# A change to a kernel

A Trainium2 kernel in raw Bass. Each change is traced through the code before it is run; then its result is given, and at the end why.

## The inputs

The reference program's inputs, by name, type and shape:

~~~text
x: float32 [12500, 64]
src: int32 [212500]
dst: int32 [212500]
edge_attr_32: float32 [212500, 32]
edge_type_200: int32 [212500]
L0_gnn_r: float32 [200, 64]
L0_gnn_W: float32 [64, 64]
L1_gnn_W1: float32 [64, 160]
L1_gnn_b1: float32 [64]
L1_gnn_W2: float32 [64, 64]
L1_gnn_b2: float32 [64]
L1_gnn_w_ih: float32 [192, 64]
L1_gnn_w_hh: float32 [192, 64]
L1_gnn_b_ih: float32 [192]
L1_gnn_b_hh: float32 [192]
L2_gnn_W1: float32 [64, 128]
L2_gnn_b1: float32 [128]
L2_gnn_W2: float32 [128, 64]
L2_gnn_b2: float32 [64]
L2_gnn_eps: float32 [1]
L3_gnn_W_l: float32 [64, 64]
L3_gnn_b_l: float32 [64]
L3_gnn_W_r: float32 [64, 64]
~~~

## The kernel

This version passes the check below. Parts that the changes do not touch are left out, as marked.

~~~python
from contextlib import ExitStack
import concourse.bass as bass
from concourse import mybir
ALU = mybir.AluOpType
ACT = mybir.ActivationFunctionType
AX_X = mybir.AxisListType.X
F32 = mybir.dt.float32
BF16 = mybir.dt.bfloat16
I32 = mybir.dt.int32
P = 128
N_NODES = 12500
N_EDGES = 212500
F = 64
EDGE_F = 32
HID = 128
J = 104
NP = J * P
JG = 4
GN = JG * P
GROUPS = J // JG
CHUNKS = 4
JC = J // CHUNKS
# ... lines 23 to 30 left out
PARTS = 2
PACK = P
BASE_MAX = NP - P
EPS = 1e-5
RING = 4
# ... lines 36 to 39 left out
def need(eng, sem, value):
    if not (isinstance(value, int) and value <= 0):
        eng.wait_ge(sem, value)
def first_then_loop(eng, n):
    yield 0
    with eng.Fori(1, n) as i:
        yield i
def gnn_kernel(nc, x_in, src_steps, src_cols, dst_cols, edge_t, w0bd, w1ab, w1c, w2b, wgate, bih, bhh,
               w21, b21, w22, b22, eps_in, wl3, wr3b, out):
    with ExitStack() as ctx:
        def sb(c, name, shape, dt=F32):
            return c.enter_context(nc.sbuf_tensor(name, shape, dt))
        def psum(c, name, shape, dt=F32):
            return c.enter_context(nc.psum_tensor(name, shape, dt))
        def lasting_sem(name):
            return ctx.enter_context(nc.semaphore(name))
        stage_sems = []
        def sem(name):
            stage_sems.append(nc.alloc_semaphore(name=name))
            return stage_sems[-1]
# ... lines 60 to 64 left out
        a_tab = nc.dram_tensor("a_tab", [NP, F], F32).ap()
        b_tab = nc.dram_tensor("b_tab", [NP, F], F32).ap()
        h2_tab = nc.dram_tensor("h2_tab", [NP, F], F32).ap()
        h3_tab = nc.dram_tensor("h3_tab", [NP, F], F32).ap()
        parts = [nc.dram_tensor(f"part{k}", [NP + P, F], F32).ap() for k in range(PARTS)]
        cnt_tab = nc.dram_tensor("cnt_tab", [J, P], F32).ap()
        def by_node(tab):
            return tab[0:NP, :].rearrange("(j p) f -> p j f", p=P)
        x_nm = sb(ctx, "x_nm", [P, J, F])
        h_nm = sb(ctx, "h_nm", [P, J, F])
        acc_t = sb(ctx, "acc_t", [P, NP])
# ... lines 76 to 80 left out
        dinv = sb(ctx, "dinv", [P, J])
        rcnt = sb(ctx, "rcnt", [P, J])
# ... lines 83 to 86 left out
        ident = sb(ctx, "ident", [P, P])
# ... lines 88 to 93 left out
        w0_sb = sb(ctx, "w0_sb", [P, P])
        w1ab_sb = sb(ctx, "w1ab_sb", [P, 2 * P])
# ... lines 96 to 98 left out
        bg_sb = sb(ctx, "bg_sb", [P, 4 * F])
        w21_sb = sb(ctx, "w21_sb", [F, HID])
        b21_sb = sb(ctx, "b21_sb", [HID, 1])
        w22_sb = sb(ctx, "w22_sb", [HID, F])
        b22_sb = sb(ctx, "b22_sb", [P, F])
        eps1 = sb(ctx, "eps1", [P, 1])
        wl3_sb = sb(ctx, "wl3_sb", [F, F])
        wr3_sb = sb(ctx, "wr3_sb", [F + 1, F])
        passed = lasting_sem("passed")
        def hold(eng, semaphore, value):
            if not (isinstance(value, int) and value <= 0):
                eng.wait_ge(semaphore, value)
                eng.sem_inc(passed, 1)
        slot_done = [[lasting_sem(f"slot_done{b}_{k}") for k in range(K)] for b in range(2)]
# ... lines 113 to 168 stand in the diff
        with ExitStack() as ph:
            norm = Norm(ph, 0, dinv)
            cols_i = sb(ph, "cols_i", [P, 2, TILES], I32)
            hi_b = sb(ph, "hi_b", [P, TILES], BF16)
            one_lo = sb(ph, "one_lo", [P, 2, P, K], BF16)
            one_hi = sb(ph, "one_hi", [P, 2, J, K], BF16)
            iota_k = sb(ph, "iota_k", [P, P, K], BF16)
            iota_i = sb(ph, "iota_i", [P, P], I32)
            pidx_i = sb(ph, "pidx_i", [P, 1], I32)
            zero_b = sb(ph, "zero_b", [P, J], BF16)
            bias_i = sb(ph, "bias_i", [P, 3 * F])
            range_p = sb(ph, "range_p", [P, 2, SUPERS])
            range_c = sb(ph, "range_c", [HALF, 2, 4])
            more_i = sb(ph, "more_i", [HALF, 2, 2], I32)
            rows = sb(ph, "rows", [1, 5, SUPERS])
            deg = sb(ph, "deg", [P, 3, J])
            ps_deg = psum(ph, "ps_deg", [P, 512])
            ps_t = psum(ph, "ps_t", [P, 4, P])
            ps_b = psum(ph, "ps_b", [P, 3, 2 * P])
            ids_in, x_loaded, w_loaded, biases_in = sem("ids_in"), sem("x_loaded"), sem("w_loaded"), sem("biases_in")
            iotas, zeros_ready, zeroed, idents = sem("iotas"), sem("zeros_ready"), sem("zeroed"), sem("idents")
            prep = sem("prep")
            ranges_ready, ranges_turned, range_cols, ranges_spread = (
                sem("ranges_ready"), sem("ranges_turned"), sem("range_cols"), sem("ranges_spread"))
            los, his, counted = sem("los"), sem("his"), sem("counted")
            zero_ready, codes_ready, deg_ready, deg_rooted = (
                sem("zero_ready"), sem("codes_ready"), sem("deg_ready"), sem("deg_rooted"))
            with nc.Block() as block:
                @block.sync
                def _(sp):
                    sp.dma_start(cols_i[:, 0, :], src_cols).then_inc(ids_in, 16)
                    sp.dma_start(cols_i[:, 1, :], dst_cols).then_inc(ids_in, 16)
                    sp.dma_start(x_nm[:, :, :], by_node(x_in)).then_inc(x_loaded, 16)
                    sp.wait_ge(zeros_ready, 1)
                    for k in range(PARTS):
                        sp.dma_start(parts[k].rearrange("(p j) f -> p (j f)", p=P),
                                     acc_t[:, 0:(J + 1) * F]).then_inc(zeroed, 16)
                    norm.store(sp, u_tab, 0)
                    sp.wait_ge(zeroed, 16 * PARTS)
                @block.gpsimd
                def _(pool):
                    pool.iota(iota_i[:, :], [[1, P]], base=0, channel_multiplier=0).then_inc(iotas, 1)
                    pool.iota(pidx_i[:, :], [[1, 1]], base=0, channel_multiplier=1).then_inc(iotas, 1)
                    pool.memset(zero_b[:, :], 0.0).then_inc(zero_ready, 1)
                    pool.memset(zero_t[:, :], 0.0).then_inc(zero_ready, 1)
                    pool.memset(acc_t[:, 0:(J + 1) * F], 0.0).then_inc(zeros_ready, 1)
                @block.scalar
                def _(act):
                    loads = ((w0_sb, w0bd), (w1ab_sb, w1ab), (w1c_sb, w1c), (w2_sb, w2b), (wg_sb, wgate),
                             (w21_sb, w21), (b21_sb, b21), (w22_sb, w22), (wl3_sb, wl3), (wr3_sb, wr3b))
                    for tile, source in loads:
                        act.dma_start(tile[:, :], source).then_inc(w_loaded, 16)
                    act.dma_start(b22_sb[:, :], b22.to_broadcast([P, F])).then_inc(w_loaded, 16)
                    act.dma_start(bias_i[:, :], bih.to_broadcast([P, 3 * F])).then_inc(biases_in, 16)
                    act.dma_start(bg_sb[:, 0:2 * F], bhh[:, 0:2 * F].to_broadcast([P, 2 * F])).then_inc(biases_in, 16)
                    act.dma_start(bg_sb[:, 3 * F:4 * F], bhh[:, 2 * F:3 * F].to_broadcast([P, F])).then_inc(biases_in, 16)
                    act.dma_start(eps1[:, :], eps_in.to_broadcast([P, 1])).then_inc(biases_in, 16)
                    act.wait_ge(w_loaded, 16 * (len(loads) + 1))
                    act.wait_ge(deg_ready, 1)
                    nc.scalar.activation(deg[:, 2, :], deg[:, 0, :], ACT.Sqrt).then_inc(deg_rooted, 1)
                    norm.activation(act)
                @block.vector
                def _(dve):
                    n = 0
                    def step(ins):
                        nonlocal n
                        n += 1
                        ins.then_inc(prep, 1)
# ... lines 237 to 268 left out
                    dve.tensor_reduce(range_p[:, 0, :], by_step, AX_X, ALU.min).then_inc(ranges_ready, 1)
                    dve.tensor_reduce(range_p[:, 1, :], by_step, AX_X, ALU.max).then_inc(ranges_ready, 1)
# ... lines 271 to 363 left out
        def before(eng, s):
# ... lines 365 to 369 left out
        with ExitStack() as ph:
# ... lines 371 to 387 left out
            win_in = [sem(f"l0_win_in{b}") for b in range(2)]
            win_x, rel_f, rel_ready, dst_spread, src_spread = (
                sem(f"l0_{n}") for n in ("win_x", "rel_f", "rel_ready", "dst_spread", "src_spread"))
            hot_ready, same_ready, dup_ready, ndup_ready, small, at_ready = (
                sem(f"l0_{n}") for n in ("hot_ready", "same_ready", "dup_ready", "ndup_ready", "small", "at_ready"))
            earlier_set = sem("l0_earlier_set")
            relx_ready, dstx_spread, hotx_ready, msgx_done = (
                sem(f"l0_{n}") for n in ("relx_ready", "dstx_spread", "hotx_ready", "msgx_done"))
            msg_main, msg_done, msg_copied, tot_done, tot_copied = (
                sem(f"l0_{n}") for n in ("msg_main", "msg_done", "msg_copied", "tot_done", "tot_copied"))
            with nc.Block() as block:
                @block.sync
                def _(sp):
                    for i in first_then_loop(sp, HALF):
                        for b in range(2):
                            s = 2 * i + b
                            base, more = window_parts(i, b, sp)
                            hold(sp, msg_done, s - 1)
                            sp.dma_start(u_win[:, b, :], u_tab[bass.ds(base, P), :]).then_inc(win_in[b], 16)
                            with sp.If(more > 0):
                                seen = before(sp, s)
                                with sp.Fori(0, more) as w:
                                    hold(sp, msg_main, s + 1)
                                    hold(sp, msgx_done, seen + w + 1)
                                    sp.dma_start(u_win[:, b, :],
                                                 u_tab[bass.ds(further(sp, base, w), P), :]).then_inc(win_x, 16)
                                    hold(sp, win_x, (seen + w + 1) * 16)
                @block.vector
                def _(dve):
# ... lines 417 to 425 left out
                    for i in first_then_loop(dve, HALF):
                        for b in range(2):
# ... lines 428 to 442 left out
                            dve.tensor_tensor(dup[:, :, :], same[:, b, :, :],
                                              ps_earlier[:, 0:1, :].to_broadcast([P, K, P]), ALU.mult).then_inc(dup_ready, 1)
                            need(dve, small, s)
                            dve.wait_ge(dup_ready, s + 1)
                            dve.tensor_reduce(ndup[:, 0, :], dup[:, :, :], AX_X, ALU.add).then_inc(ndup_ready, 1)
                            need(dve, at_ready, s)
                            dve.wait_ge(ndup_ready, s + 1)
                            dve.scalar_tensor_tensor(out=ndup[:, 1, :], in0=ndup[:, 0, :], scalar=0.0,
                                                     in1=spare[:, tiles], op0=ALU.is_gt, op1=ALU.mult).then_inc(small, 1)
                            for k in range(K - PARTS, K):
                                need(dve, slot_done[b][k], 16 * i)
                            dve.wait_ge(small, s + 1)
                            dve.tensor_tensor(row_at[:, b, :], ndup[:, 1, :], srcf[:, tiles], ALU.add).then_inc(at_ready, 1)
# ... lines 456 to 473 left out
                def _(pe):
# ... lines 475 to 497 left out
                    for i in first_then_loop(pe, HALF):
                        for b in range(2):
                            s = 2 * i + b
                            word = pe.value_load(meta[0:1, bass.ds(s, 1)], min_val=0, max_val=BASE_MAX * PACK + PACK - 1)
                            more = word % PACK
                            if not (isinstance(s, int) and s == 0):
# ... lines 504 to 511 left out
                            with pe.If(more > 0):
                                seen = before(pe, s)
                                with pe.Fori(0, more) as w:
                                    hold(pe, relx_ready, seen + w + 1)
                                    for k in range(K):
                                        last = pe.matmul(ps_dst[:, k, :], relxb[:, k:k + 1].to_broadcast([P, P]),
# ... lines 518 to 530 left out
                def _(act):
                    def copy_total(b, s, i_of):
                        act.wait_ge(tot_done, s + 1)
                        for k in range(K - PARTS, K):
                            hold(act, slot_done[b][k], 16 * i_of)
                        nc.scalar.activation(total[:, b, :, :], ps_tot[:, :, :], ACT.Copy).then_inc(tot_copied, 1)
                    for i in first_then_loop(act, HALF):
                        for b in range(2):
                            s = 2 * i + b
                            if not (isinstance(s, int) and s == 0):
# ... lines 541 to 543 left out
                            nc.scalar.activation(msg[:, b, :, :], ps_msg[:, b, :, :], ACT.Copy).then_inc(msg_copied, 1)
                    copy_total(1, SUPERS - 1, HALF - 1)
                @block.gpsimd
                def _(pool):
                    for i in first_then_loop(pool, HALF):
                        for b in range(2):
                            s = 2 * i + b
                            hold(pool, at_ready, s + 1)
                            hold(pool, tot_copied, s + 1)
                            for k in range(K):
                                if k >= PARTS:
                                    hold(pool, slot_done[b][k - PARTS], 16 * i + 16)
                                else:
                                    hold(pool, slot_done[1 - b][k + K - PARTS], 16 * i + (16 if b else 0))
                                pool.indirect_dma_start(
                                    parts[k % PARTS][:, :], bass.IndirectOffsetOnAxis(ap=row_at[:, b, k:k + 1], axis=0),
                                    total[:, b, k, :], None, compute_op=ALU.add).then_inc(slot_done[b][k], 16)
                    for b in range(2):
                        for k in range(K):
# ... lines 563 to 706 stand in the diff
                    s = RING * i + r
                    hold(sp, landed[r], LANDED * i)
                    sp.dma_start(idx[:, r, :], src_steps[bass.ds(s, 1), :, :].rearrange("s p k -> p (s k)")
                                 ).then_inc(idx_in[r], 16)
        def gather_rows(pool, idx, idx_in, table, dest, landed, used):
            for i in first_then_loop(pool, TURNS):
                for r in range(RING):
                    s = RING * i + r
                    hold(pool, used, s - RING + 1)
                    hold(pool, idx_in[r], 16 * i + 16)
                    for k in range(K):
                        pool.indirect_dma_start(
                            dest[:, r, k, :], None, table[:, :],
                            bass.IndirectOffsetOnAxis(ap=idx[:, r, k:k + 1], axis=0)).then_inc(landed[r], 16)
        end_stage()
        with ExitStack() as ph:
# ... lines 723 to 734 left out
            ps_dst = psum(ph, "ps_dst1", [P, K, P])
            ps_pre = psum(ph, "ps_pre", [P, 2, K, F])
            ps_seg = psum(ph, "ps_seg1", [P, 2, 4, P])
            ps_iota = psum(ph, "ps_iota1", [P, 4, P])
            idx_in, win_in, edge_in, landed = ([sem(f"l1_{n}{r}") for r in range(RING)]
                                               for n in ("idx_in", "win_in", "edge_in", "landed"))
            iota_set, cleared, ones_ready, win_x, rel_f, rel_ready, dst_spread, hot_t_ready, hot_ready = (
                sem(f"l1_{n}") for n in ("iota_set", "cleared", "ones_ready", "win_x", "rel_f", "rel_ready", "dst_spread",
                                         "hot_t_ready", "hot_ready"))
            relx_ready, dstx_spread, hotx_ready, prex_done, segx_hot, segx_done = (
                sem(f"l1_{n}") for n in ("relx_ready", "dstx_spread", "hotx_ready", "prex_done", "segx_hot", "segx_done"))
            pre_main, pre_done, pre_added, act_ready, seg_main, acc_done = (
                sem(f"l1_{n}") for n in ("pre_main", "pre_done", "pre_added", "act_ready", "seg_main", "acc_done"))
            with nc.Block() as block:
                @block.sync
                def _(sp):
                    for i in first_then_loop(sp, TURNS):
                        for r in range(RING):
# ... lines 753 to 755 left out
                            sp.dma_start(idx[:, r, :], src_steps[bass.ds(s, 1), :, :].rearrange("s p k -> p (s k)")
                                         ).then_inc(idx_in[r], 16)
                            hold(sp, pre_done, s - RING + 1)
                            sp.dma_start(edge[:, r, :], edge_t[:, bass.ds(s * ST, ST)]).then_inc(edge_in[r], 16)
                            sp.dma_start(b_win[:, r, :], b_tab[bass.ds(base, P), :]).then_inc(win_in[r], 16)
                            with sp.If(more > 0):
                                seen = before(sp, s)
                                with sp.Fori(0, more) as w:
                                    hold(sp, pre_main, s + 1)
                                    hold(sp, prex_done, seen + w + 1)
                                    sp.dma_start(b_win[:, r, :],
                                                 b_tab[bass.ds(further(sp, base, w), P), :]).then_inc(win_x, 16)
                                    hold(sp, win_x, (seen + w + 1) * 16)
                @block.gpsimd
                def _(pool):
                    gather_rows(pool, idx, idx_in, a_tab, a_rows, landed, pre_added)
                @block.vector
                def _(dve):
                    def one_hots(b, offsets):
                        return dve.tensor_tensor(hot[:, b, :, :], ps_iota[:, 0:1, :].to_broadcast([P, K, P]),
                                                 offsets[:, :, None].to_broadcast([P, K, P]), ALU.is_equal)
                    dve.tensor_copy(ps_iota[:, 0, :], iotab[:, :]).then_inc(iota_set, 1)
                    dve.memset(acc_t[:, :], 0.0).then_inc(cleared, 1)
# ... lines 779 to 788 left out
                    def accumulate(b, s, base):
                        cols = acc_t[0:F + 1, bass.ds(base, P)]
                        need(dve, acc_done, s)
                        dve.wait_ge(seg_main, s + 1)
                        dve.tensor_tensor(cols, cols, ps_seg[0:F + 1, b, 0, :], ALU.add).then_inc(acc_done, 1)
# ... lines 794 to 810 left out
                    for i in first_then_loop(dve, TURNS):
                        for r in range(RING):
# ... lines 813 to 850 left out
                            dve.tensor_tensor(pre[:, b, :, :], ps_pre[:, b, :, :], a_rows[:, r, :, :],
                                              ALU.add).then_inc(pre_added, 1)
# ... lines 853 to 929 left out
                def _(act):
                    act.wait_ge(ones_ready, 1)
                    for i in first_then_loop(act, TURNS):
                        for r in range(RING):
                            s = RING * i + r
                            b = r % 2
                            hold(act, pre_added, s + 1)
                            nc.scalar.activation(act_rows[:, b, :, 0:F], pre[:, b, :, :], ACT.Relu).then_inc(act_ready, 1)
        end_stage()
        with ExitStack() as ph:
            c5 = ExitStack()
            h_st = sb(c5, "h_st5", [P, 2, JG, F])
# ... lines 942 to 953 left out
            cnt_out, cnt_back, cnt_turned, cnt_copied, cnt_max = (
                sem(f"n2_{n}") for n in ("cnt_out", "cnt_back", "cnt_turned", "cnt_copied", "cnt_max"))
            acc_staged, staged, ha_done, ha_copied, g_done, g_biased, rz_ready, rh, pre_n, n_ready, d1, d2, d3, x_done = (
                sem(f"n2_{n}") for n in ("acc_staged", "staged", "ha_done", "ha_copied", "g_done", "g_biased", "rz_ready", "rh",
                                         "pre_n", "n_ready", "d1", "d2", "d3", "x_done"))
            with nc.Block() as block:
                @block.sync
                def _(sp):
                    sp.dma_start(cnt_tab.rearrange("(a j) p -> a (j p)", a=1), acc_t[F:F + 1, :]).then_inc(cnt_out, 16)
                    sp.wait_ge(cnt_out, 16)
                    sp.dma_start(cnt_j[:, :], cnt_tab).then_inc(cnt_back, 16)
                    sp.wait_ge(cnt_back, 16)
                @block.gpsimd
                def _(pool):
                    def blend(b, g):
                        cols = bass.ds(g * JG, JG)
# ... lines 970 to 1031 left out
                def _(dve):
# ... lines 1033 to 1036 left out
                    def finish(b, g):
                        cols = bass.ds(g * JG, JG)
# ... lines 1039 to 1062 left out
            norm = Norm(ph, 2, smalls_before=9 * CHUNKS)
            with nc.Block() as block:
                @block.vector
                def _(dve):
                    norm.vector(dve)
                @block.scalar
                def _(act):
                    norm.activation(act)
                @block.sync
                def _(sp):
                    norm.store(sp, h2_tab, 1)
        def edge_sums(layer, table):
            with ExitStack() as ph:
                idx = sb(ph, f"idx{layer}", [P, RING, K], I32)
                rows_of = sb(ph, f"h_rows{layer}", [P, RING, K, F])
# ... lines 1078 to 1086 left out
                with nc.Block() as block:
                    @block.sync
                    def _(sp):
                        load_indices(sp, idx, idx_in, landed)
                    @block.gpsimd
                    def _(pool):
                        gather_rows(pool, idx, idx_in, table, rows_of, landed, seg_done)
                    @block.vector
                    def _(dve):
# ... lines 1096 to 1102 left out
                        for i in first_then_loop(dve, TURNS):
                            for r in range(RING):
# ... lines 1105 to 1113 left out
                                cols = acc_t[0:F, bass.ds(base, P)]
# ... lines 1115 to 1156 left out
        with ExitStack() as ph:
            c6 = ExitStack()
            h_st = sb(c6, "h_st6", [P, 2, JG, F])
            z_t = sb(c6, "z_t", [F, 2, GN])
            hid = sb(c6, "hid", [HID, 2, GN])
            upd = sb(c6, "upd6", [P, 2, JG, F])
            ps_h = psum(c6, "ps_h6", [F, 2, GN])
            ps_hid = psum(c6, "ps_hid", [HID, 2, GN])
            ps_out = psum(c6, "ps_out6", [P, 2, 8, F])
            staged, turned, z_ready, hid_done, hid_ready, out_ready, upd_ready, x_done = (
                sem(f"n3_{n}") for n in ("staged", "turned", "z_ready", "hid_done", "hid_ready", "out_ready",
                                         "upd_ready", "x_done"))
            with nc.Block() as block:
                @block.gpsimd
                def _(pool):
                    for i in first_then_loop(pool, GROUPS // 2):
                        for b in range(2):
                            g = 2 * i + b
                            hold(pool, turned, g - 1)
                            pool.tensor_copy(h_st[:, b, :, :], h_nm[:, bass.ds(g * JG, JG), :]).then_inc(staged, 1)
                @block.tensor
                def _(pe):
                    def turn(b, g):
# ... lines 1180 to 1202 left out
                def _(act):
                    for i in first_then_loop(act, GROUPS // 2):
                        for b in range(2):
                            g = 2 * i + b
                            act.wait_ge(hid_done, g + 1)
                            need(act, out_ready, g - 1)
                            nc.scalar.activation(hid[:, b, :], ps_hid[:, b, :], ACT.Relu,
                                                 bias=b21_sb[:, 0:1]).then_inc(hid_ready, 1)
                @block.vector
                def _(dve):
                    def finish(b, g):
                        cols = bass.ds(g * JG, JG)
# ... lines 1215 to 1232 left out
            norm = Norm(ph, 3, smalls_before=13 * CHUNKS)
            with nc.Block() as block:
                @block.vector
                def _(dve):
                    norm.vector(dve)
                @block.scalar
                def _(act):
                    norm.activation(act)
                @block.sync
                def _(sp):
                    norm.store(sp, h3_tab, 2)
# ... lines 1244 to 1246 left out
        with ExitStack() as ph:
            h_st = sb(ph, "h_st7", [P, 2, JG, F])
            acc_st = sb(ph, "acc_st", [F, 2, GN])
            h_t = sb(ph, "h_t7", [F + 1, 2, GN])
# ... lines 1251 to 1254 left out
            ones_set, staged, acc_staged, turned, h_t_ready, l_done, r_done, meaned, summed, x_done, stored = (
                sem(f"n4_{n}") for n in ("ones_set", "staged", "acc_staged", "turned", "h_t_ready", "l_done", "r_done",
                                         "meaned", "summed", "x_done", "stored"))
            with nc.Block() as block:
                @block.gpsimd
                def _(pool):
                    for i in first_then_loop(pool, GROUPS // 2):
                        for b in range(2):
                            g = 2 * i + b
                            hold(pool, turned, g - 1)
                            pool.tensor_copy(h_st[:, b, :, :], h_nm[:, bass.ds(g * JG, JG), :]).then_inc(staged, 1)
                            hold(pool, l_done, g - 1)
                            pool.tensor_copy(acc_st[:, b, :], acc_t[0:F, bass.ds(g * GN, GN)]).then_inc(acc_staged, 1)
# ... lines 1268 to 1291 left out
                def _(act):
                    for i in first_then_loop(act, GROUPS // 2):
                        for b in range(2):
                            g = 2 * i + b
                            act.wait_ge(turned, g + 1)
                            need(act, r_done, g - 1)
                            nc.scalar.activation(h_t[0:F, b, :], ps_h[:, b, :], ACT.Copy).then_inc(h_t_ready, 1)
                @block.vector
                def _(dve):
                    dve.memset(h_t[F:F + 1, :, :], 1.0).then_inc(ones_set, 1)
                    for i in first_then_loop(dve, GROUPS // 2):
                        for b in range(2):
                            g = 2 * i + b
                            cols = bass.ds(g * JG, JG)
# ... lines 1306 to 1317 left out
                def _(sp):
                    for c in range(2):
                        cc = slice(c * (J // 2), (c + 1) * (J // 2))
                        sp.wait_ge(x_done, (c + 1) * GROUPS // 2)
                        sp.dma_start(by_node(out)[:, cc, :], x_nm[:, cc, :]).then_inc(stored, 16)
                    sp.wait_ge(stored, 32)
# ... lines 1324 to 1380 left out
~~~

## The check

Each version is built for the chip and then run in the instruction-level simulator with its race detector on. The run must end, and the outputs must be finite and agree with the reference within bounds. A version can fail by a data race, a semaphore race, a deadlock, NaN or inf, wrong values, a read of memory that it has not written, or a refusal by the build. The simulator fills memory that was never written with NaN and refuses most reads of bytes that still belong to an earlier tile.

## Change 1, to the kernel above

~~~diff
--- before.py
+++ after.py
@@ -113,56 +113,58 @@
         (centered, squared, var_ready, rooted, normed, table_stored, ln_small) = (
             lasting_sem(n) for n in ("centered", "squared", "var_ready", "rooted", "normed", "table_stored", "ln_small"))
         class Norm:
-            def __init__(self, c, turn, scale=None, smalls_before=0):
+            def __init__(self, c, turn, scale=None, smalls_before=0, bounds=None):
                 self.sq = sb(c, f"sq_{turn}", [P, J, F])
                 self.st = sb(c, f"st_{turn}", [P, 5, J])
                 self.scale = scale
                 self.chunks_before = turn * CHUNKS
-                self.smalls_before = smalls_before
+                self.smalls = smalls_before
+                bounds = bounds or [c * JC for c in range(CHUNKS + 1)]
+                self.chunks = [slice(bounds[c], bounds[c + 1]) for c in range(CHUNKS)]
+            def small(self, dve, ins):
+                ins.then_inc(ln_small, 1)
+                self.smalls += 1
+                dve.wait_ge(ln_small, self.smalls)
+            def center(self, dve, c):
+                st, cc = self.st, self.chunks[c]
+                width = cc.stop - cc.start
+                self.small(dve, dve.tensor_reduce(st[:, 0, cc], x_nm[:, cc, :], AX_X, ALU.add))
+                self.small(dve, dve.tensor_scalar(st[:, 1, cc], st[:, 0, cc], -1.0 / F, None, ALU.mult))
+                dve.tensor_tensor(h_nm[:, cc, :], x_nm[:, cc, :], st[:, 1, cc, None].to_broadcast([P, width, F]),
+                                  ALU.add).then_inc(centered, 1)
+            def variance(self, dve, c):
+                st, cc = self.st, self.chunks[c]
+                dve.wait_ge(squared, self.chunks_before + c + 1)
+                self.small(dve, dve.tensor_reduce(st[:, 2, cc], self.sq[:, cc, :], AX_X, ALU.add))
+                dve.tensor_scalar(st[:, 3, cc], st[:, 2, cc], 1.0 / F, EPS, ALU.mult, ALU.add).then_inc(var_ready, 1)
+            def rescale(self, dve, c):
+                st, cc = self.st, self.chunks[c]
+                width = cc.stop - cc.start
+                dve.wait_ge(rooted, self.chunks_before + c + 1)
+                self.small(dve, dve.reciprocal(st[:, 1, cc], st[:, 4, cc]))
+                if self.scale is not None:
+                    self.small(dve, dve.tensor_tensor(st[:, 1, cc], st[:, 1, cc], self.scale[:, cc], ALU.mult))
+                dve.scalar_tensor_tensor(out=h_nm[:, cc, :], in0=h_nm[:, cc, :], scalar=0.0,
+                                         in1=st[:, 1, cc, None].to_broadcast([P, width, F]), op0=ALU.max,
+                                         op1=ALU.mult).then_inc(normed, 1)
             def vector(self, dve):
-                st, before, n = self.st, self.chunks_before, self.smalls_before
-                parts_of = [slice(c * JC, (c + 1) * JC) for c in range(CHUNKS)]
-                for c, cc in enumerate(parts_of):
-                    dve.tensor_reduce(st[:, 0, cc], x_nm[:, cc, :], AX_X, ALU.add).then_inc(ln_small, 1)
-                    n += 1
-                    dve.wait_ge(ln_small, n)
-                    dve.tensor_scalar(st[:, 1, cc], st[:, 0, cc], -1.0 / F, None, ALU.mult).then_inc(ln_small, 1)
-                    n += 1
-                    dve.wait_ge(ln_small, n)
-                    dve.tensor_tensor(h_nm[:, cc, :], x_nm[:, cc, :], st[:, 1, cc, None].to_broadcast([P, JC, F]),
-                                      ALU.add).then_inc(centered, 1)
-                for c, cc in enumerate(parts_of):
-                    dve.wait_ge(squared, before + c + 1)
-                    dve.tensor_reduce(st[:, 2, cc], self.sq[:, cc, :], AX_X, ALU.add).then_inc(ln_small, 1)
-                    n += 1
-                    dve.wait_ge(ln_small, n)
-                    dve.tensor_scalar(st[:, 3, cc], st[:, 2, cc], 1.0 / F, EPS, ALU.mult,
-                                      ALU.add).then_inc(var_ready, 1)
-                for c, cc in enumerate(parts_of):
-                    dve.wait_ge(rooted, before + c + 1)
-                    dve.reciprocal(st[:, 1, cc], st[:, 4, cc]).then_inc(ln_small, 1)
-                    n += 1
-                    dve.wait_ge(ln_small, n)
-                    if self.scale is not None:
-                        dve.tensor_tensor(st[:, 1, cc], st[:, 1, cc], self.scale[:, cc], ALU.mult).then_inc(ln_small, 1)
-                        n += 1
-                        dve.wait_ge(ln_small, n)
-                    dve.scalar_tensor_tensor(out=h_nm[:, cc, :], in0=h_nm[:, cc, :], scalar=0.0,
-                                             in1=st[:, 1, cc, None].to_broadcast([P, JC, F]), op0=ALU.max,
-                                             op1=ALU.mult).then_inc(normed, 1)
+                for part in (self.center, self.variance, self.rescale):
+                    for c in range(CHUNKS):
+                        part(dve, c)
+            def square(self, act, c):
+                cc = self.chunks[c]
+                act.wait_ge(centered, self.chunks_before + c + 1)
+                nc.scalar.activation(self.sq[:, cc, :], h_nm[:, cc, :], ACT.Square).then_inc(squared, 1)
+            def root(self, act, c):
+                cc = self.chunks[c]
+                act.wait_ge(var_ready, self.chunks_before + c + 1)
+                nc.scalar.activation(self.st[:, 4, cc], self.st[:, 3, cc], ACT.Sqrt).then_inc(rooted, 1)
             def activation(self, act):
-                before = self.chunks_before
-                for c in range(CHUNKS):
-                    cc = slice(c * JC, (c + 1) * JC)
-                    act.wait_ge(centered, before + c + 1)
-                    nc.scalar.activation(self.sq[:, cc, :], h_nm[:, cc, :], ACT.Square).then_inc(squared, 1)
-                for c in range(CHUNKS):
-                    cc = slice(c * JC, (c + 1) * JC)
-                    act.wait_ge(var_ready, before + c + 1)
-                    nc.scalar.activation(self.st[:, 4, cc], self.st[:, 3, cc], ACT.Sqrt).then_inc(rooted, 1)
+                for part in (self.square, self.root):
+                    for c in range(CHUNKS):
+                        part(act, c)
             def store(self, sp, table, stored_before):
-                for c in range(CHUNKS):
-                    cc = slice(c * JC, (c + 1) * JC)
+                for c, cc in enumerate(self.chunks):
                     sp.wait_ge(normed, self.chunks_before + c + 1)
                     sp.dma_start(by_node(table)[:, cc, :], h_nm[:, cc, :]).then_inc(table_stored, 16)
                 sp.wait_ge(table_stored, 16 * CHUNKS * (stored_before + 1))
@@ -563,144 +565,162 @@
                             pool.wait_ge(slot_done[b][k], 16 * HALF)
         end_stage()
         with ExitStack() as ph:
-            sums = [acc_t[:, 0:J * F].rearrange("p (j f) -> p j f", f=F),
-                    acc_t[:, J * F:2 * J * F].rearrange("p (j f) -> p j f", f=F)]
-            c3 = ExitStack()
-            agg = sb(c3, "agg", [P, 2, JG, F])
-            agg_t = sb(c3, "agg_t", [P, 2, 2, P])
-            upd = sb(c3, "upd", [P, 2, JG, F])
-            ps_at = psum(c3, "ps_at", [P, 2, 4, P])
-            ps_out = psum(c3, "ps_out", [P, 2, 8, F])
-            HJ = J // 2
-            parts_in, pairs_added, agg_ready, agg_turned, agg_t_ready, out_ready, upd_ready, x_updated = (
-                sem(f"n0_{n}") for n in ("parts_in", "pairs_added", "agg_ready", "agg_turned", "agg_t_ready",
-                                         "out_ready", "upd_ready", "x_updated"))
-            part_in = [[sem(f"n0_part{k}_{c}") for c in range(2)] for k in range(PARTS)]
+            AB = 2
+            LAG = 13
+            ends = (7, 14, 20, GROUPS)
+            sums = [acc_t[:, k * J * F:(k + 1) * J * F].rearrange("p (j f) -> p j f", f=F) for k in range(PARTS)]
+            norm = Norm(ph, 1, smalls_before=5 * CHUNKS, bounds=[0] + [e * JG for e in ends])
+            agg = sb(ph, "agg", [P, 3, JG, F])
+            agg_t = sb(ph, "agg_t", [P, AB, 2, P])
+            upd = sb(ph, "upd", [P, 3, JG, F])
+            h_t = sb(ph, "h_t", [P, AB, 2, P])
+            ab = sb(ph, "ab", [P, 3, 2, JG, F])
+            ps_at = psum(ph, "ps_at", [P, AB, 4, P])
+            ps_out = psum(ph, "ps_out", [P, AB, 8, F])
+            ps_ht = psum(ph, "ps_ht", [P, AB, 4, P])
+            ps_ab = psum(ph, "ps_ab", [P, AB, 2, 4 * F])
+            agg_ready, agg_turned, agg_t_ready, out_ready, upd_ready, x_updated = (
+                sem(f"n0_{n}") for n in ("agg_ready", "agg_turned", "agg_t_ready", "out_ready", "upd_ready", "x_updated"))
+            turned, turned_copied, ab_done, ab_copied = (
+                sem(f"n0_{n}") for n in ("turned", "turned_copied", "ab_done", "ab_copied"))
+            part_in = [sem(f"n0_part_in{c}") for c in range(CHUNKS)]
+            ab_out = [sem(f"n0_ab_out{b}") for b in range(3)]
+            def chunk_of(g):
+                return sum(g >= e for e in ends)
             with nc.Block() as block:
                 @block.sync
                 def _(sp):
-                    for c in range(2):
+                    for c, cc in enumerate(norm.chunks):
                         for k in range(PARTS):
-                            sp.dma_start(sums[k][:, c * HJ:(c + 1) * HJ, :],
-                                         by_node(parts[k])[:, c * HJ:(c + 1) * HJ, :]).then_inc(part_in[k][c], 16)
+                            sp.dma_start(sums[k][:, cc, :], by_node(parts[k])[:, cc, :]).then_inc(part_in[c], 16)
+                    for g in range(GROUPS):
+                        sp.wait_ge(ab_copied, g + 1)
+                        for end, tab in enumerate((a_tab, b_tab)):
+                            rows_of = tab[g * GN:(g + 1) * GN, :].rearrange("(j p) f -> p j f", p=P)
+                            sp.dma_start(rows_of, ab[:, g % 3, end, :, :]).then_inc(ab_out[g % 3], 16)
+                    for b in range(3):
+                        sp.wait_ge(ab_out[b], 32 * len(range(b, GROUPS, 3)))
+                @block.gpsimd
+                def _(pool):
+                    def update(g):
+                        cols = slice(g * JG, (g + 1) * JG)
+                        pool.wait_ge(upd_ready, g + 1)
+                        pool.tensor_tensor(x_nm[:, cols, :], x_nm[:, cols, :], upd[:, g % 3, :, :],
+                                           ALU.add).then_inc(x_updated, 1)
+                    for g in range(GROUPS):
+                        cols = slice(g * JG, (g + 1) * JG)
+                        pool.wait_ge(part_in[chunk_of(g)], 16 * PARTS)
+                        if g >= 3:
+                            pool.wait_ge(agg_turned, g - 2)
+                        pool.tensor_tensor(agg[:, g % 3, :, :], sums[0][:, cols, :], sums[1][:, cols, :],
+                                           ALU.add).then_inc(agg_ready, 1)
+                        if g >= 2:
+                            update(g - 2)
+                    update(GROUPS - 2)
+                    update(GROUPS - 1)
                 @block.vector
                 def _(dve):
-                    for c in range(2):
-                        for k in (0, 1):
-                            dve.wait_ge(part_in[k][c], 16)
-                    def update(b, g):
+                    for g in range(GROUPS):
                         dve.wait_ge(out_ready, g + 1)
-                        dve.tensor_tensor(upd[:, b, :, :], ps_out[:, b, 0:JG, :],
-                                          dinv[:, bass.ds(g * JG, JG), None].to_broadcast([P, JG, F]),
+                        if g >= 3:
+                            dve.wait_ge(x_updated, g - 2)
+                        dve.tensor_tensor(upd[:, g % 3, :, :], ps_out[:, g % AB, 0:JG, :],
+                                          dinv[:, g * JG:(g + 1) * JG, None].to_broadcast([P, JG, F]),
                                           ALU.mult).then_inc(upd_ready, 1)
-                        dve.wait_ge(upd_ready, g + 1)
-                        cols = bass.ds(g * JG, JG)
-                        dve.tensor_tensor(x_nm[:, cols, :], x_nm[:, cols, :], upd[:, b, :, :],
-                                          ALU.add).then_inc(x_updated, 1)
-                    for i in first_then_loop(dve, GROUPS // 2):
-                        for b in range(2):
-                            g = 2 * i + b
-                            cols = bass.ds(g * JG, JG)
-                            need(dve, agg_turned, g - 1)
-                            dve.tensor_tensor(agg[:, b, :, :], sums[0][:, cols, :], sums[1][:, cols, :],
-                                              ALU.add).then_inc(agg_ready, 1)
-                            if not (isinstance(g, int) and g == 0):
-                                update(1 - b, g - 1)
-                    update(1, GROUPS - 1)
+                        for c, end in enumerate(ends[:-1]):
+                            if g == end + 1:
+                                dve.wait_ge(x_updated, end)
+                                norm.center(dve, c)
+                            if g == end + 2:
+                                norm.variance(dve, c)
+                            if g == end + 3:
+                                norm.rescale(dve, c)
                     dve.wait_ge(x_updated, GROUPS)
+                    norm.center(dve, CHUNKS - 1)
+                    norm.variance(dve, CHUNKS - 1)
+                    norm.rescale(dve, CHUNKS - 1)
                 @block.tensor
                 def _(pe):
-                    for i in first_then_loop(pe, GROUPS // 2):
-                        for b in range(2):
-                            g = 2 * i + b
-                            pe.wait_ge(agg_ready, g + 1)
-                            need(pe, agg_t_ready, g - 1)
-                            for q in range(2):
-                                last = pe.transpose(ps_at[:, b, q, :],
-                                                    agg[:, b, 2 * q:2 * q + 2, :].rearrange("p a f -> p (a f)"),
-                                                    ident[:, :])
-                            last.then_inc(agg_turned, 1)
-                            pe.wait_ge(agg_t_ready, g + 1)
-                            need(pe, upd_ready, g - 1)
-                            for q in range(2):
-                                last = pe.matmul(ps_out[:, b, 2 * q:2 * q + 2, :].rearrange("p a f -> p (a f)"),
-                                                 agg_t[:, b, q, :], w0_sb[:, :], start=True, stop=True)
-                            last.then_inc(out_ready, 1)
+                    def turn_sum(g):
+                        pe.wait_ge(agg_ready, g + 1)
+                        if g >= AB:
+                            pe.wait_ge(agg_t_ready, g - AB + 1)
+                        for q in range(2):
+                            last = pe.transpose(ps_at[:, g % AB, q, :],
+                                                agg[:, g % 3, 2 * q:2 * q + 2, :].rearrange("p a f -> p (a f)"),
+                                                ident[:, :])
+                        last.then_inc(agg_turned, 1)
+                    def layer_out(g):
+                        pe.wait_ge(agg_t_ready, g + 1)
+                        if g >= AB:
+                            pe.wait_ge(upd_ready, g - AB + 1)
+                        for q in range(2):
+                            last = pe.matmul(ps_out[:, g % AB, 2 * q:2 * q + 2, :].rearrange("p a f -> p (a f)"),
+                                             agg_t[:, g % AB, q, :], w0_sb[:, :], start=True, stop=True)
+                        last.then_inc(out_ready, 1)
+                    def turn_h(g):
+                        pe.wait_ge(normed, CHUNKS + chunk_of(g) + 1)
+                        if g >= AB:
+                            pe.wait_ge(turned_copied, g - AB + 1)
+                        for q in range(2):
+                            j = g * JG + 2 * q
+                            last = pe.transpose(ps_ht[:, g % AB, q, :],
+                                                h_nm[:, j:j + 2, :].rearrange("p a f -> p (a f)"), ident[:, :])
+                        last.then_inc(turned, 1)
+                    def ends_of(g):
+                        pe.wait_ge(turned_copied, g + 1)
+                        if g >= AB:
+                            pe.wait_ge(ab_copied, g - AB + 1)
+                        for q in range(2):
+                            last = pe.matmul(ps_ab[:, g % AB, q, :], h_t[:, g % AB, q, :], w1ab_sb[:, :],
+                                             start=True, stop=True)
+                        last.then_inc(ab_done, 1)
+                    for t in range(GROUPS + LAG + 1):
+                        if t < GROUPS:
+                            turn_sum(t)
+                        if LAG <= t < GROUPS + LAG:
+                            turn_h(t - LAG)
+                        if 1 <= t <= GROUPS:
+                            layer_out(t - 1)
+                        if t > LAG:
+                            ends_of(t - LAG - 1)
                 @block.scalar
                 def _(act):
-                    for i in first_then_loop(act, GROUPS // 2):
-                        for b in range(2):
-                            g = 2 * i + b
-                            act.wait_ge(agg_turned, g + 1)
-                            need(act, out_ready, g - 1)
-                            nc.scalar.activation(agg_t[:, b, :, :], ps_at[:, b, 0:2, :], ACT.Copy).then_inc(agg_t_ready, 1)
-            c3.close()
-            norm = Norm(ph, 1, smalls_before=5 * CHUNKS)
-            h_st = sb(ph, "h_st", [P, 2, JG, F])
-            h_t = sb(ph, "h_t", [P, 2, 2, P])
-            ab = sb(ph, "ab", [P, 2, 2, JG, F])
-            ps_ht = psum(ph, "ps_ht", [P, 2, 4, P])
-            ps_ab = psum(ph, "ps_ab", [P, 2, 2, 4 * F])
-            staged, turned, turned_copied, ab_done, ab_copied = (
-                sem(f"n1_{n}") for n in ("staged", "turned", "turned_copied", "ab_done", "ab_copied"))
-            ab_out = [sem(f"n1_ab_out{b}") for b in range(2)]
-            with nc.Block() as block:
-                @block.vector
-                def _(dve):
-                    norm.vector(dve)
-                    for i in first_then_loop(dve, GROUPS // 2):
-                        for b in range(2):
-                            g = 2 * i + b
-                            dve.wait_ge(ab_done, g + 1)
-                            need(dve, ab_out[b], 32 * i)
-                            dve.tensor_copy(ab[:, b, :, :, :].rearrange("p e (q c) f -> p q e (c f)", c=2),
-                                            ps_ab[:, b, :, :].rearrange("p q (e m) -> p q e m", e=2)
-                                            ).then_inc(ab_copied, 1)
-                @block.gpsimd
-                def _(pool):
-                    pool.wait_ge(normed, 2 * CHUNKS)
-                    for i in first_then_loop(pool, GROUPS // 2):
-                        for b in range(2):
-                            g = 2 * i + b
-                            hold(pool, turned, g - 1)
-                            pool.tensor_copy(h_st[:, b, :, :], h_nm[:, bass.ds(g * JG, JG), :]).then_inc(staged, 1)
-                @block.tensor
-                def _(pe):
-                    for i in first_then_loop(pe, GROUPS // 2):
-                        for b in range(2):
-                            g = 2 * i + b
-                            pe.wait_ge(staged, g + 1)
-                            need(pe, turned_copied, g - 1)
-                            for q in range(2):
-                                last = pe.transpose(ps_ht[:, b, q, :],
-                                                    h_st[:, b, 2 * q:2 * q + 2, :].rearrange("p a f -> p (a f)"),
-                                                    ident[:, :])
-                            last.then_inc(turned, 1)
-                            pe.wait_ge(turned_copied, g + 1)
-                            need(pe, ab_copied, g - 1)
-                            for q in range(2):
-                                last = pe.matmul(ps_ab[:, b, q, :], h_t[:, b, q, :], w1ab_sb[:, :], start=True, stop=True)
-                            last.then_inc(ab_done, 1)
-                @block.scalar
-                def _(act):
-                    norm.activation(act)
-                    for i in first_then_loop(act, GROUPS // 2):
-                        for b in range(2):
-                            g = 2 * i + b
-                            act.wait_ge(turned, g + 1)
-                            need(act, ab_done, g - 1)
-                            nc.scalar.activation(h_t[:, b, :, :], ps_ht[:, b, 0:2, :], ACT.Copy).then_inc(turned_copied, 1)
-                @block.sync
-                def _(sp):
-                    for i in first_then_loop(sp, GROUPS // 2):
-                        for b in range(2):
-                            g = 2 * i + b
-                            hold(sp, ab_copied, g + 1)
-                            for end, tab in enumerate((a_tab, b_tab)):
-                                rows_of = tab[bass.ds(g * GN, GN), :].rearrange("(j p) f -> p j f", p=P)
-                                sp.dma_start(rows_of, ab[:, b, end, :, :]).then_inc(ab_out[b], 16)
-                    for b in range(2):
-                        sp.wait_ge(ab_out[b], 32 * (GROUPS // 2))
+                    def keep_sum(g):
+                        act.wait_ge(agg_turned, g + 1)
+                        if g >= AB:
+                            act.wait_ge(out_ready, g - AB + 1)
+                        nc.scalar.activation(agg_t[:, g % AB, :, :], ps_at[:, g % AB, 0:2, :],
+                                             ACT.Copy).then_inc(agg_t_ready, 1)
+                    def keep_h(g):
+                        act.wait_ge(turned, g + 1)
+                        if g >= AB:
+                            act.wait_ge(ab_done, g - AB + 1)
+                        nc.scalar.activation(h_t[:, g % AB, :, :], ps_ht[:, g % AB, 0:2, :],
+                                             ACT.Copy).then_inc(turned_copied, 1)
+                    def keep_ends(g):
+                        act.wait_ge(ab_done, g + 1)
+                        if g >= 3:
+                            act.wait_ge(ab_out[g % 3], 32 * (g // 3))
+                        nc.scalar.activation(ab[:, g % 3, :, :, :].rearrange("p e (q c) f -> p q e (c f)", c=2),
+                                             ps_ab[:, g % AB, :, :].rearrange("p q (e m) -> p q e m", e=2),
+                                             ACT.Copy).then_inc(ab_copied, 1)
+                    for t in range(GROUPS + LAG + 2):
+                        if t < GROUPS:
+                            keep_sum(t)
+                        if LAG <= t < GROUPS + LAG:
+                            keep_h(t - LAG)
+                        if t >= LAG + 2:
+                            keep_ends(t - LAG - 2)
+                        for c, end in enumerate(ends[:-1]):
+                            if t == end + 2:
+                                norm.square(act, c)
+                            if t == end + 3:
+                                norm.root(act, c)
+                        if t == GROUPS + 1:
+                            norm.square(act, CHUNKS - 1)
+                        if t == GROUPS + 2:
+                            norm.root(act, CHUNKS - 1)
         def load_indices(sp, idx, idx_in, landed):
             for i in first_then_loop(sp, TURNS):
                 for r in range(RING):
~~~

### Trace

1. The hunks, in order.
   - `Norm`: adds `bounds`, `chunks`, a running `self.smalls`, and the per-chunk pieces `center`, `variance`, `rescale`, `square`, `root`. `vector`, `activation` and `store` now loop over them. It touches `sq_`, `st_`, `h_nm`, `x_nm`, `ln_small`, `centered`, `squared`, `var_ready`, `rooted` and `normed`.
   - Set-up of the layer 0 node stage: one stage instead of two, with `ends = (7, 14, 20, GROUPS)`. `agg`, `upd` and `ab` get three slots; `agg_t` and `h_t` keep two. Four PSUM tensors, `part_in[4]` and `ab_out[3]` are declared.
   - sync: part loads per chunk, then the `a_tab`/`b_tab` stores.
   - gpsimd: the sum of the parts and the `x_nm` update, moved off Vector.
   - vector: `upd`, with norm pieces interleaved.
   - tensor: four pieces skewed by `LAG = 13`; `h_st` is gone.
   - scalar: three copies plus square and root; the `ab` copy moves here from Vector.

2. Norm counts. With a scale, one chunk makes 2 + 1 + 2 = 5 `ln_small` increments, and turn 0 ends at 20 = `5 * CHUNKS`. Turn 1 has no scale: 4 per chunk, ending at 36, which equals `smalls_before=9 * CHUNKS` of turn 2. Turn 3's 13 * 4 = 52 follows. Each `small` waits for its own count immediately, so the interleaved order cannot confuse it. Turn 1 had no table store before and has none now, so `table_stored` still matches `stored_before` 1 and 2.

3. Chunk bounds. `[0] + [e * JG for e in ends]` gives 0, 28, 56, 80, 104. `chunk_of(6)` = 0, `chunk_of(7)` = 1, `chunk_of(20)` = 3, `chunk_of(25)` = 3. Group 6 covers columns 24..27, inside chunk 0. `width` replaces `JC` in the broadcasts, so shapes 28, 28, 24, 24 agree.

4. Loading. `sums[k]` takes 6656 words each, 13312 in total, exactly `NP`. Two DMAs add 16 each to `part_in[c]`. Could one's partial increments satisfy the wait? The wait is `16 * PARTS` = 32, the full sum of both, as the DMA page of the Trainium skill requires. Closed.

5. Three-slot buffers. Pool at g = 3 writes `agg[:, 0]` after `agg_turned >= 1`, which is `turn_sum(0)`. At g = 25, slot 1, it waits for 23, i.e. `turn_sum(22)`. Vector at g = 3 rewrites `upd` slot 0 after `x_updated >= 1`, i.e. update(0). For `ab`, Scalar at g = 3 waits `ab_out[0] >= 32`; at g = 25, `ab_out[1] >= 256`, which is eight stores pairs (1, 4, ..., 22). Could the next pair's increments blur the value? Sync issues group g's pair only after `ab_copied >= g + 1`, behind that very wait. Final waits are 9, 9 and 8 pairs: 288, 288, 256. They match.

6. Two-slot buffers. `agg_t`: `keep_sum(g)` waits `out_ready >= g - 1`, so `layer_out(g-2)` has read it. `h_t`: `keep_h(g)` waits `ab_done >= g - 1`. PSUM: `turn_sum` waits `agg_t_ready >= g - 1`; `layer_out` waits `upd_ready >= g - 1`; `turn_h` waits `turned_copied >= g - 1`; `ends_of` waits `ab_copied >= g - 1`. Each is the reader of group g-2 in the same slot.

7. PSUM banks. Each slot is 4 * 128 * 4 = 2048 B, 8 * 64 * 4 = 2048 B, 2048 B, and 2 * 256 * 4 = 2048 B. Four tensors of two slots make eight banks, the exact total. No PSUM tensor of the outer context is printed. A slot is a whole bank, so PE on slot g % 2 and a reader on the other slot never share one. The second `start=True` in a `ps_ab` bank clears bits but not data, by the PSUM page of the Trainium skill, and both matmuls are complete groups on disjoint columns. Closed.

8. SBUF. `sq` 26624, `st` 2080, `agg` 3072, `agg_t` 2048, `upd` 3072, `h_t` 2048, `ab` 6144: 45088 B. Phase 0 already holds the same `sq` and `st`, plus `cols_i` with two int32 per tile. At least 212500 / 128, about 1661, tiles means over 13 KB there, and `hi_b` adds 3.3 KB, besides the other tables. The new stage does not obviously exceed that peak.

9. `x_nm` and Norm. Vector at g = 8 waits `x_updated >= 7`: updates 0..6, columns 0..27. The pool may then be updating columns 28 onward while `center(0)` reads 0..27, which is disjoint. At g = 15 it waits 14, at g = 21 it waits 20, at the end 26. `rescale` overwrites `h_nm` in place after `rooted`, which follows `var_ready`, which follows `squared`, so Scalar's read is done. The PE read in `turn_h(g)` waits `CHUNKS + chunk_of(g) + 1`: 5 for g = 0, 6 for g = 7, 8 for g = 20. Turn 0 left 4, so no stale count satisfies it.

10. Is there a cycle around the first chunk? `center(0)` sits after `upd(8)`, needing `layer_out(8)` at PE t = 9, needing `keep_sum(8)` at Scalar t = 8. The pool reaches update(6) in its g = 8 trip, needing only `agg_turned >= 6`. Scalar's `square` is at t = 9, after `keep_sum(9)`. `variance(0)` sits after `upd(9)`: `layer_out(9)` at PE t = 10 needs `keep_sum(9)`, already before the square. `root` at t = 10 follows `keep_sum(10)`, which `layer_out(10)` needs for `upd(10)` and `rescale(0)`. PE meets `turn_h(0)` at t = 13, after all of these. No cycle.

11. A middle trip with both chains, t = 22 (end = 20). PE: `turn_sum(22)`, `turn_h(9)` with normed 6 (set by Vector at g = 17), `layer_out(21)` needing Scalar t = 21, `ends_of(8)` needing `keep_h(8)` of Scalar t = 21 and `ab_copied >= 7`, i.e. `keep_ends(6)`, also t = 21. Scalar t = 22 does `keep_sum(22)`, `keep_h(9)`, `keep_ends(7)` needing `ends_of(7)` from PE t = 21, then `square(2)` needing `upd(21)` and `center(2)`. Those follow `layer_out(21)`, which needs nothing of Scalar's t = 22. Closed.

12. The tail. The last `center(3)` needs update(25), after `layer_out(25)` at PE t = 26. Scalar squares at t = 27 and roots at t = 28; `keep_h(14)` and `keep_h(15)` ahead of them need chunk 2, normed at Vector g = 23. PE needs chunk 3 only at t = 33 for `turn_h(20)`. The PE loop ends at t = 39 with `ends_of(25)`, Scalar's at t = 40 with `keep_ends(25)`. All 26 groups are covered.

13. Operand legality and values. Pool touches only `agg`, `sums`, `x_nm` and `upd`, all SBUF. The Scalar copy of `ps_ab` reads PSUM and writes fp32 SBUF; both views are [P, 2, 2, 128] with the same q, e, (c f) order as the removed Vector copy. `h_nm[:, j:j + 2, :]` is 128 contiguous words, the same transpose input that `h_st` used to hold. The direct store from `ab` uses the same row order.

14. Weighing. No wait cycle, reused slot or miscount was found. The riskiest new access is PE's direct read of `h_nm` while Vector normalizes later chunks. It is closed by `pe.wait_ge(normed, CHUNKS + chunk_of(g) + 1)`. Remaining doubt lies in the full eight banks with some declarations left out, and in SBUF space. The forecast is a pass.

Verdict before the run: it passes the check (chance of passing: 86 in 100).

### Result

The version passed the check.

## Why change 1 passed

A near version deadlocked:

~~~text
DeadlockException: Deadlock detected!
simulate(): machine quiescent with 11 timeline(s) still parked — deadlock:
  Core 0: DVE waits for PE, PE waits for DVE.
  The program has branches, so an instruction said to be still to come may never run.
  Core 0: DVE is stuck at I-2213 (EventSemaphore, just before kernel.py:627): n0_out_ready (Sem127) is 10 and must be >= 11. PE I-2398 (Matmult, kernel.py:658) would add 1, but comes 4 instructions after I-2393, where PE is stuck; 15 more instructions would add to it.
[cut]
~~~

From that version to this one:

~~~diff
--- before.py
+++ after.py
@@ -567,5 +567,5 @@
         with ExitStack() as ph:
             AB = 2
-            LAG = 11
+            LAG = 13
             ends = (7, 14, 20, GROUPS)
             sums = [acc_t[:, k * J * F:(k + 1) * J * F].rearrange("p (j f) -> p j f", f=F) for k in range(PARTS)]
~~~

The interleaved stage could most easily have broken by deadlock between PE and Vector, and `LAG = 13` prevents it. PE issues `turn_h(t - LAG)` before `layer_out(t - 1)` in each trip. `turn_h(0)` waits for `normed` 5, which `rescale(0)` supplies. Vector runs `rescale(0)` at g = 10 (`g == end + 3`, end = 7), after waiting `out_ready >= 11`, which `layer_out(10)` supplies at PE t = 11.

With `LAG = 11`, `turn_h(0)` also falls at t = 11, ahead of `layer_out(10)`, so each engine waits for the other. The message agrees: Vector has `n0_out_ready` at 10 and needs 11, and PE's supplying Matmult I-2398 comes 4 instructions after the place where PE is stuck. That the stuck PE wait is the one on `normed` is read from the code; the message does not name it. The 15 further increments match groups 11 to 25.

With `LAG = 13`, `turn_h(0)` is at t = 13. Chunk 1's `turn_h(7)` is at t = 20, after `layer_out(17)` at t = 18. Chunk 2's `turn_h(14)` is at t = 27, after `layer_out(23)` at t = 24. The rule comes from the code: an engine takes its waits in program order, so none may precede work that its supplier needs.

On a chip. No chip run of this version is shown, and a pass in the simulator leaves that open.

The trace in hindsight. The forecast was right. Step 10 decided it: "PE meets `turn_h(0)` at t = 13, after all of these". The near version fails at exactly that point.

Step 10 also has one false phrase. It says update(6) comes in the pool's g = 8 trip "needing only `agg_turned >= 6`". `update` also waits `upd_ready >= 7`, and the trip waits on `part_in[1]`. `upd(6)` precedes `center(0)` on Vector, so no cycle follows.

Step 14 ranks the `h_nm` read as riskiest but not the lag. Chunk 1's lag was never compared with `layer_out(17)`; it holds, 20 against 18.

Steps 7 and 8 rested partly on left-out declarations. The pass settles that the kernel builds with the eight banks and the SBUF space.

To carry over. When a skewed software pipeline interleaves two chains on one in-order engine, compare for each chunk the trip of the consumer's wait with the trip of the last work its supplier needs, counting order within a trip.
